# A change to a kernel

A Trainium2 kernel in raw Bass. Each change is traced through the code before it is run; then its result is given, and at the end why.

## The inputs

The reference program's inputs, by name, type and shape:

~~~text
r_dense_x: float32 [2048, 128]
ids: int32 [2048, 26]
tbl_0: float32 [12500, 128]
tbl_1: float32 [1250, 128]
tbl_2: float32 [12500, 128]
tbl_3: float32 [125000, 128]
tbl_4: float32 [12500, 128]
tbl_5: float32 [12500, 128]
tbl_6: float32 [1000, 128]
tbl_7: float32 [12500, 128]
tbl_8: float32 [1000, 128]
tbl_9: float32 [1250, 128]
tbl_10: float32 [12500, 128]
tbl_11: float32 [1000, 128]
tbl_12: float32 [1000, 128]
tbl_13: float32 [1000, 128]
tbl_14: float32 [1000, 128]
tbl_15: float32 [1250, 128]
tbl_16: float32 [1250, 128]
tbl_17: float32 [1250, 128]
tbl_18: float32 [1250, 128]
tbl_19: float32 [1250, 128]
tbl_20: float32 [1250, 128]
tbl_21: float32 [1000, 128]
tbl_22: float32 [1000, 128]
tbl_23: float32 [1250, 128]
tbl_24: float32 [1000, 128]
tbl_25: float32 [1000, 128]
W_top1: float32 [479, 512]
b_top1: float32 [512]
W_top2: float32 [512, 256]
b_top2: float32 [256]
W_top3: float32 [256, 1]
~~~

## The kernel

This version passes the check below.

~~~python
from contextlib import ExitStack
import numpy as np
import concourse.bass as bass
from concourse import mybir
from concourse.alu_op_type import AluOpType as ALU
ACT = mybir.ActivationFunctionType
F32 = mybir.dt.float32
F32R = mybir.dt.float32r
I32 = mybir.dt.int32
P = 128
B = 2048
D = 128
F = 26
TILES = B // P
CT = 2
CHUNKS = TILES // CT
CS = CT * P
Q = 32
QUADS = P // Q
ONE_HOT = [6, 8, 11, 12, 13, 14, 21, 22]
GATHERED = [f for f in range(F) if f not in ONE_HOT]
NO, NG = len(ONE_HOT), len(GATHERED)
ROWS = 1000
KT = 8
RP = ROWS // KT
DENSE = 26
ORDER = GATHERED + [DENSE] + ONE_HOT
NF = F + 1
NROW = NG + 1
GROUP = 4
GROUPS = [list(range(g, min(g + GROUP, NROW))) for g in range(0, NROW, GROUP)]
NGR = len(GROUPS)
GS = NF - 1
PK = (NF - 1) // 2
PAIRS = PK * NF
ZT = [(s, min(P, PAIRS - s)) for s in range(0, PAIRS, P)]
H1, H2 = 512, 256
T1, T2 = H1 // P, H2 // P
OH_RING = 16
UNITS = NO * KT
TR_USES = NO + CT * NGR
RAWS = 4
PARTS = 16
assert UNITS % OH_RING == 0 and PAIRS == NF * (NF - 1) // 2
def build(nc, t_, out):
    ctx = ExitStack()
    with ctx:
        def sb(name, shape, dt=F32):
            return ctx.enter_context(nc.sbuf_tensor(name, shape, dt))
        def pb(name, shape):
            return ctx.enter_context(nc.psum_tensor(name, shape, F32))
        def sem(name):
            return ctx.enter_context(nc.semaphore(name))
        gather_ids = [sb(f"gather_ids{t}", [P, F], I32) for t in range(CT)]
        rows = [sb(f"rows{t}", [P, NROW, D]) for t in range(CT)]
        xt = [sb(f"xt{t}", [P, P, NF]) for t in range(CT)]
        dense_t = [sb(f"dense_t{t}", [P, P]) for t in range(CT)]
        onehot_ids = sb("onehot_ids", [P, NO, CS], I32)
        ids_from = sb("ids_from", [P, NO, CS])
        onehot = sb("onehot", [P, OH_RING, CS], F32R)
        raw = [sb(f"raw{i}", [P, KT, D]) for i in range(RAWS)]
        table = sb("table", [P, NO, 2, KT, D], F32R)
        first_i = sb("first_i", [P, 1], I32)
        first = sb("first", [P, 1])
        ident = sb("ident", [P, P])
        lower = sb("lower", [P, PK, PK])
        zs = sb("zs", [P, GS, Q])
        packed = sb("packed", [P, PK, NF])
        zt = sb("zt", [P, len(ZT), P])
        h1 = sb("h1", [P, T1, P])
        h2 = sb("h2", [P, T2, P])
        w1 = sb("w1", [P, len(ZT) + 1, H1])
        w2 = sb("w2", [P, T1, H2])
        cols = sb("cols", [P, T1 + T2 + T2])
        y = sb("y", [P, TILES])
        ps_tr = [pb(f"ps_tr{i}", [P, 512]) for i in range(2)]
        ps_gram = [pb(f"ps_gram{t}", [P, Q, Q]) for t in range(CT)]
        ps_zt = pb("ps_zt", [P, 512])
        ps_mlp = pb("ps_mlp", [P, 512])
        ps_y = ps_zt[:, len(ZT) * P:len(ZT) * P + 1]
        s_gids = [sem(f"s_gids{t}") for t in range(CT)]
        s_oids = sem("s_oids")
        s_from = sem("s_from")
        s_dense = [sem(f"s_dense{t}") for t in range(CT)]
        s_rows = [[sem(f"s_rows{t}_{g}") for g in range(NGR)] for t in range(CT)]
        s_raw = [sem(f"s_raw{i}") for i in range(RAWS)]
        s_w = sem("s_w")
        s_cols = sem("s_cols")
        s_out = sem("s_out")
        s_ident = sem("s_ident")
        s_const = sem("s_const")
        s_first = sem("s_first")
        s_high = sem("s_high")
        s_low = sem("s_low")
        s_unit = sem("s_unit")
        s_unit_used = sem("s_unit_used")
        s_tr = sem("s_tr")
        s_evac = sem("s_evac")
        s_gram = sem("s_gram")
        s_zero = sem("s_zero")
        s_zs = sem("s_zs")
        s_pack1 = sem("s_pack1")
        s_packed = sem("s_packed")
        s_ztps = sem("s_ztps")
        s_zt = sem("s_zt")
        s_h1ps = sem("s_h1ps")
        s_h1 = sem("s_h1")
        s_h2ps = sem("s_h2ps")
        s_h2 = sem("s_h2")
        s_yps = sem("s_yps")
        s_y = sem("s_y")
        s_carrier = {e: sem(f"s_carrier_{e}") for e in ("dve", "pool", "sp")}
        dense_v = t_["r_dense_x"].rearrange("(p t) d -> p t d", t=TILES)
        ids_v = t_["ids"].rearrange("(p t) f -> p t f", t=TILES)
        def use_of_table(c, j):
            return j if isinstance(c, int) and c == 0 else (c * TR_USES) + (NGR + j)
        def use_of_group(c, t, g):
            return NO + g if t == 0 else (c * TR_USES) + (NO + t * NGR + g)
        def table_bank(c, j):
            return ps_tr[use_of_table(0 if isinstance(c, int) and c == 0 else 2, j) % 2]
        def group_bank(t, g):
            return ps_tr[use_of_group(0, t, g) % 2]
        groups = [f"T{g}" for g in range(NGR)]
        rest = " ".join(groups[4:])
        AFTER_LOOKUP = f"Z T0 3 L1 T1 4 T2 L2 2 T3 L3 3 {rest} 4".split()
        AFTER_GRAM = f"2 T0 2 T1 3 Z 1 T2 2 L1 T3 3 L2 {rest} 2 L3 1".split()
        LAST = f"T0 T1 Z T2 L1 T3 L2 L3 {rest}".split()
        def schedule(t, mlp, turn):
            order = AFTER_GRAM if t else AFTER_LOOKUP
            return [w for w in order if w.isdigit() or (turn if w[0] == "T" else mlp)]
        def tile_of(c, t, what):
            if what[0] == "T":
                return c, t + 1, int(what[1:])
            return (c, t - 1) if t > 0 else (c - 1, CT - 1)
        def row_copies(c, t, g):
            return ((c + t // CT) + 1) * (16 * len([r for r in GROUPS[g] if r < NG]))
        block = ctx.enter_context(nc.Block())
        @block.sync
        def _(sp):
            def load_gather_ids(c, t):
                sp.dma_start(gather_ids[t][:, :], ids_v[:, bass.ds(c * CT + t, 1), :].rearrange("p o f -> p (o f)")
                             ).then_inc(s_gids[t], 16)
            def load_dense(c, t):
                sp.dma_start(rows[t][:, NG, :], dense_v[:, bass.ds(c * CT + t, 1), :].rearrange("p o d -> p (o d)")
                             ).then_inc(s_dense[t], 16)
            def load_onehot_ids(c):
                sp.dma_start(onehot_ids[:, :, :].rearrange("p a s -> p (a s)"),
                             t_["ids_onehot"][bass.ds(c, 1), :].to_broadcast([P, NO * CS])).then_inc(s_oids, 16)
            def ahead(c):
                for t in range(CT):
                    for g in range(NGR):
                        n = len([r for r in GROUPS[g] if r < NG])
                        if n:
                            sp.wait_ge(s_rows[t][g], (c + 1) * (16 * n))
                            sp.sem_inc(s_carrier["sp"], 1)
                    load_gather_ids(c + 1, t)
                    if t == 0:
                        sp.wait_ge(s_from, c + 1)
                        sp.sem_inc(s_carrier["sp"], 1)
                        load_onehot_ids(c + 1)
                    sp.wait_ge(s_tr, (c * CT + (t + 1)) * NGR)
                    sp.sem_inc(s_carrier["sp"], 1)
                    load_dense(c + 1, t)
            for t in range(CT):
                load_gather_ids(0, t)
            for j, f in enumerate(ONE_HOT):
                if j >= RAWS:
                    sp.wait_ge(s_low, j - RAWS + 1)
                sp.dma_start(raw[j % RAWS][0:RP, :, :], t_[f"tbl_{f}"].rearrange("(p k) d -> p k d", k=KT)
                             ).then_inc(s_raw[j % RAWS], 16)
                if j == 0:
                    load_onehot_ids(0)
                    sp.dma_start(cols[:, :], t_["cols"]).then_inc(s_cols, 16)
            for t in range(CT):
                load_dense(0, t)
            full = sum(n == P for _, n in ZT)
            sp.dma_start(w1[:, 0:full, :], t_["w1"][0:full * P, :].rearrange("(k p) n -> p k n", p=P)).then_inc(s_w, 16)
            sp.dma_start(w1[0:ZT[-1][1], full, :], t_["w1"][full * P:PAIRS, :]).then_inc(s_w, 16)
            sp.dma_start(w1[:, len(ZT), :], t_["w1"][PAIRS:PAIRS + D, :]).then_inc(s_w, 16)
            sp.dma_start(w2[:, :, :], t_["W_top2"].rearrange("(k p) n -> p k n", p=P)).then_inc(s_w, 16)
            ahead(0)
            with sp.Fori(1, CHUNKS - 1) as c:
                ahead(c)
            sp.wait_ge(s_y, TILES)
            sp.dma_start(out.rearrange("(p t) o -> p (t o)", t=TILES), y[:, :]).then_inc(s_out, 16)
            sp.wait_ge(s_out, 16)
        @block.gpsimd
        def _(pool):
            def gather(c):
                for t in range(CT):
                    pool.wait_ge(s_gids[t], (c + 1) * 16)
                    if not isinstance(c, int) or c > 0:
                        pool.wait_ge(s_tr, ((c - 1) * CT + (t + 1)) * NGR)
                    pool.sem_inc(s_carrier["pool"], 1)
                    for r, f in enumerate(GATHERED):
                        pool.indirect_dma_start(
                            rows[t][:, r, :], None, t_[f"tbl_{f}"],
                            bass.IndirectOffsetOnAxis(ap=gather_ids[t][:, f:f + 1], axis=0)
                        ).then_inc(s_rows[t][r // GROUP], 16)
            pool.iota(first_i[:, :], pattern=[[0, 1]], base=0, channel_multiplier=-KT).then_inc(s_const, 1)
            pool.memset(ident[:, :], 0.0).then_inc(s_ident, 1)
            pool.memset(lower[:, :, :], 1.0).then_inc(s_const, 1)
            pool.wait_ge(s_ident, 1)
            pool.affine_select(out=ident[:, :], in_=ident[:, :], compare_op=ALU.not_equal, fill=1.0,
                               base=0, pattern=[[-1, P]], channel_multiplier=1).then_inc(s_ident, 1)
            pool.wait_ge(s_const, 2)
            pool.affine_select(out=lower[:, :, :], in_=lower[:, :, :], compare_op=ALU.is_gt, fill=0.0,
                               base=1, pattern=[[1, PK], [-1, PK]], channel_multiplier=0).then_inc(s_const, 1)
            gather(0)
            with pool.Fori(1, CHUNKS) as c:
                gather(c)
        @block.vector
        def _(dve):
            def make_units(c, lo, hi):
                for u in range(lo, hi):
                    j, k = divmod(u, KT)
                    if not isinstance(c, int) or c > 0:
                        dve.wait_ge(s_unit_used, (c - 1) * UNITS + (UNITS + u - OH_RING + 1))
                    elif u >= OH_RING:
                        dve.wait_ge(s_unit_used, u - OH_RING + 1)
                    nc.vector.tensor_scalar(onehot[0:RP, u % OH_RING, :], ids_from[0:RP, j, :],
                                            float(k), None, ALU.is_equal).then_inc(s_unit, 1)
            def units_start(c):
                dve.wait_ge(s_from, c + 1)
                make_units(c, 0, OH_RING)
            def pack(c, t):
                dve.wait_ge(s_gram, c * CT + (t + 1))
                nc.vector.transpose(zs[:, :, :], ps_gram[t][:, :, 0:GS].rearrange("p s g -> p g s")).then_inc(s_zs, 1)
                dve.wait_ge(s_zs, c * CT + (t + 1))
                if t > 0 or not isinstance(c, int) or c > 0:
                    dve.wait_ge(s_ztps, c * CT + t)
                nc.vector.tensor_copy(packed[:, :, :], zs[:, GS - 1:GS - 1 - PK:-1, NF - 1::-1][:, :, 0:NF]
                                      ).then_inc(s_pack1, 1)
                dve.wait_ge(s_pack1, c * CT + (t + 1))
                dve.sem_inc(s_carrier["dve"], 1)
                nc.vector.copy_predicated(packed[:, :, 0:PK], lower[:, :, :].bitcast(I32), zs[:, 0:PK, 0:PK]
                                          ).then_inc(s_packed, 1)
            for t in range(CT):
                nc.vector.memset(ps_gram[t][:, :, :], 0.0).then_inc(s_zero, 1)
            dve.wait_ge(s_const, 1)
            nc.vector.tensor_copy(first[:, :], first_i[:, :]).then_inc(s_first, 1)
            for j in range(NO):
                dve.wait_ge(s_high, j + 1)
                nc.vector.tensor_tensor(table[0:RP, j, 1, :, :], raw[j % RAWS][0:RP, :, :],
                                        table[0:RP, j, 0, :, :].bitcast(F32), ALU.subtract).then_inc(s_low, 1)
                if j == 0:
                    dve.wait_ge(s_from, 1)
                make_units(0, j * KT, (j + 1) * KT)
            dve.wait_ge(s_const, 3)
            pack(0, 0)
            units_start(1)
            def chunk(c):
                pack(c - 1, CT - 1)
                make_units(c, OH_RING, UNITS)
                for t in range(CT - 1):
                    pack(c, t)
            with dve.Fori(1, CHUNKS - 1) as c:
                chunk(c)
                units_start(c + 1)
            chunk(CHUNKS - 1)
            pack(CHUNKS - 1, CT - 1)
        @block.scalar
        def _(act):
            def evac_table(c, j):
                act.wait_ge(s_unit_used, c * UNITS + (j + 1) * KT)
                if j == 0 and (not isinstance(c, int) or c > 0):
                    act.wait_ge(s_gram, c * CT)
                for t in range(CT):
                    i = nc.scalar.copy(xt[t][:, :, NROW + j], table_bank(c, j)[:, t * P:(t + 1) * P])
                i.then_inc(s_evac, 1)
            def evac_tables(c):
                for j in range(NO):
                    evac_table(c, j)
            def shift_ids(c):
                act.wait_ge(s_oids, (c + 1) * 16)
                if not isinstance(c, int) or c > 0:
                    act.wait_ge(s_unit, c * UNITS)
                nc.scalar.activation(ids_from[0:RP, :, :], onehot_ids[0:RP, :, :], ACT.Identity,
                                     bias=first[0:RP, :]).then_inc(s_from, 1)
            def evac_group(c, t, g):
                act.wait_ge(s_tr, (c * CT + t) * NGR + (g + 1))
                if g == 0 and (t >= CT or not isinstance(c, int) or c > 0):
                    act.wait_ge(s_gram, c * CT + (t - CT + 1))
                n, a = len(GROUPS[g]), GROUPS[g][0]
                bank, x = group_bank(t, g), xt[t % CT]
                if NG in GROUPS[g]:
                    k = GROUPS[g].index(NG)
                    nc.scalar.copy(dense_t[t % CT][:, :], bank[:, k * P:(k + 1) * P])
                nc.scalar.copy(x[:, :, a:a + n].rearrange("p s f -> p f s"),
                               bank[:, 0:n * P].rearrange("p (f s) -> p f s", f=n)).then_inc(s_evac, 1)
            def evac_zt(c, t):
                act.wait_ge(s_ztps, c * CT + (t + 1))
                full = sum(n == P for _, n in ZT)
                nc.scalar.copy(zt[:, 0:full, :].rearrange("p k s -> p (k s)"), ps_zt[:, 0:full * P])
                nc.scalar.copy(zt[0:ZT[-1][1], full, :], ps_zt[0:ZT[-1][1], full * P:(full + 1) * P]).then_inc(s_zt, 1)
            def relu1(c, t):
                act.wait_ge(s_h1ps, c * CT + (t + 1))
                for j in range(T1):
                    i = nc.scalar.activation(h1[:, j, :], ps_mlp[:, j * P:(j + 1) * P], ACT.Relu,
                                             bias=cols[:, j:j + 1])
                i.then_inc(s_h1, 1)
            def relu2(c, t):
                act.wait_ge(s_h2ps, c * CT + (t + 1))
                for j in range(T2):
                    i = nc.scalar.activation(h2[:, j, :], ps_mlp[:, j * P:(j + 1) * P], ACT.Relu,
                                             bias=cols[:, T1 + j:T1 + j + 1])
                i.then_inc(s_h2, 1)
            def keep_y(c, t):
                act.wait_ge(s_yps, c * CT + (t + 1))
                nc.scalar.copy(y[:, bass.ds(c * CT + t, 1)], ps_y).then_inc(s_y, 1)
            work = {"Z": evac_zt, "L1": relu1, "L2": relu2, "L3": keep_y, "T": evac_group}
            def do(c, t, what):
                work[what.rstrip("01234") if what[0] == "T" else what](*tile_of(c, t, what))
            def step(c, t, mlp=True, turn=True):
                for what in schedule(t, mlp, turn):
                    if not what.isdigit():
                        do(c, t, what)
            def high(j):
                act.wait_ge(s_raw[j % RAWS], 16 * (j // RAWS + 1))
                nc.scalar.copy(table[0:RP, j, 0, :, :], raw[j % RAWS][0:RP, :, :]).then_inc(s_high, 1)
            high(0)
            act.wait_ge(s_first, 1)
            shift_ids(0)
            for j in range(1, min(RAWS, NO)):
                high(j)
            act.wait_ge(s_cols, 16)
            for j in range(NO):
                evac_table(0, j)
                if j + RAWS < NO:
                    high(j + RAWS)
            for g in range(NGR):
                evac_group(0, 0, g)
            step(0, 0, mlp=False)
            shift_ids(1)
            step(0, 1)
            with act.Fori(1, CHUNKS - 1) as c:
                evac_tables(c)
                step(c, 0)
                shift_ids(c + 1)
                step(c, 1)
            evac_tables(CHUNKS - 1)
            step(CHUNKS - 1, 0, turn=False)
            for what in LAST:
                do(CHUNKS - 1, 0 if what[0] == "T" else 1, what)
            for what in ("Z", "L1", "L2", "L3"):
                work[what](CHUNKS - 1, CT - 1)
        @block.tensor
        def _(pe):
            def bank_free(use):
                if not isinstance(use, int) or use >= 2:
                    pe.wait_ge(s_evac, use - 1)
            def lookup(c):
                for j in range(NO):
                    bank_free(use_of_table(c, j))
                    for k in range(KT):
                        pe.wait_ge(s_unit, c * UNITS + (j * KT + k + 1))
                        if isinstance(c, int) and c == 0 and k == 0:
                            pe.wait_ge(s_low, j + 1)
                        for part in range(2):
                            i = nc.tensor.matmul(table_bank(c, j)[:, 0:CS], table[0:RP, j, part, k, :],
                                                 onehot[0:RP, (j * KT + k) % OH_RING, :],
                                                 start=(k == 0 and part == 0), stop=(k == KT - 1 and part == 1))
                        i.then_inc(s_unit_used, 1)
            def turn(c, t, g):
                bank_free(use_of_group(c, t, g))
                if any(r < NG for r in GROUPS[g]):
                    pe.wait_ge(s_rows[t % CT][g], row_copies(c, t, g))
                if NG in GROUPS[g]:
                    pe.wait_ge(s_dense[t % CT], ((c + t // CT) + 1) * 16)
                for k, r in enumerate(GROUPS[g]):
                    i = nc.tensor.transpose(group_bank(t, g)[:, k * P:(k + 1) * P], rows[t % CT][:, r, :], ident[:, :])
                i.then_inc(s_tr, 1)
            def gram(c, t, lo, hi):
                if lo == 0:
                    pe.wait_ge(s_evac, use_of_group(c, t + 1, 0))
                    if not isinstance(c, int) or c > 0:
                        pe.wait_ge(s_zs, (c - 1) * CT + (t + 1))
                    else:
                        pe.wait_ge(s_zero, CT)
                for s in range(lo, hi):
                    for q in range(QUADS):
                        i = nc.tensor.matmul(ps_gram[t][q * Q:q * Q + GS, s, 0:GS], xt[t][:, q * Q + s, 0:GS],
                                             xt[t][:, q * Q + s, 1:NF], start=True, stop=True)
                if hi == Q:
                    i.then_inc(s_gram, 1)
            def turn_pairs(c, t):
                pe.wait_ge(s_packed, c * CT + (t + 1))
                if t > 0 or not isinstance(c, int) or c > 0:
                    pe.wait_ge(s_y, c * CT + t)
                flat = packed[:, :, :].rearrange("p k i -> p (k i)")
                for k, (a, n) in enumerate(ZT):
                    i = nc.tensor.transpose(ps_zt[0:n, k * P:(k + 1) * P], flat[:, a:a + n], ident[:, :])
                i.then_inc(s_ztps, 1)
            def layer1(c, t):
                pe.wait_ge(s_zt, c * CT + (t + 1))
                if t > 0 or not isinstance(c, int) or c > 0:
                    pe.wait_ge(s_h2, c * CT + t)
                else:
                    pe.wait_ge(s_w, 16 * 4)
                for j in range(T1):
                    for k in range(len(ZT) + 1):
                        n = ZT[k][1] if k < len(ZT) else D
                        x = zt[0:n, k, :] if k < len(ZT) else dense_t[t][:, :]
                        i = nc.tensor.matmul(ps_mlp[:, j * P:(j + 1) * P], w1[0:n, k, j * P:(j + 1) * P], x,
                                             start=(k == 0), stop=(k == len(ZT)))
                i.then_inc(s_h1ps, 1)
            def layer2(c, t):
                pe.wait_ge(s_h1, c * CT + (t + 1))
                for j in range(T2):
                    for k in range(T1):
                        i = nc.tensor.matmul(ps_mlp[:, j * P:(j + 1) * P], w2[:, k, j * P:(j + 1) * P], h1[:, k, :],
                                             start=(k == 0), stop=(k == T1 - 1))
                i.then_inc(s_h2ps, 1)
            def layer3(c, t):
                pe.wait_ge(s_h2, c * CT + (t + 1))
                for k in range(T2):
                    i = nc.tensor.matmul(ps_y, h2[:, k, :], cols[:, T1 + T2 + k:T1 + T2 + k + 1],
                                         start=(k == 0), stop=(k == T2 - 1))
                i.then_inc(s_yps, 1)
            work = {"Z": turn_pairs, "L1": layer1, "L2": layer2, "L3": layer3, "T": turn}
            def do(c, t, what):
                work[what.rstrip("01234") if what[0] == "T" else what](*tile_of(c, t, what))
            def step(c, t, mlp=True, turn=True):
                done = 0
                for what in schedule(t, mlp, turn):
                    if what.isdigit():
                        gram(c, t, done, done + int(what) * (Q // PARTS))
                        done += int(what) * (Q // PARTS)
                    else:
                        do(c, t, what)
                assert done == Q
            pe.wait_ge(s_ident, 2)
            pe.wait_ge(s_cols, 16)
            lookup(0)
            for g in range(NGR):
                turn(0, 0, g)
            step(0, 0, mlp=False)
            step(0, 1)
            with pe.Fori(1, CHUNKS - 1) as c:
                lookup(c)
                step(c, 0)
                step(c, 1)
            lookup(CHUNKS - 1)
            step(CHUNKS - 1, 0, turn=False)
            for what in LAST:
                do(CHUNKS - 1, 0 if what[0] == "T" else 1, what)
            gram(CHUNKS - 1, 1, 0, Q)
            for what in ("Z", "L1", "L2", "L3"):
                work[what](CHUNKS - 1, CT - 1)
def pair_row(a, b):
    f, g = min(a, b), max(a, b)
    return f * NF - f * (f + 1) // 2 + (g - f - 1)
def kernel(**inputs):
    import concourse.bacc as bacc
    from concourse.bass_utils import run_bass_kernel_spmd
    nc = bacc.Bacc("TRN2", target_bir_lowering=False, num_devices=1)
    x = {name: np.ascontiguousarray(a) for name, a in inputs.items()}
    slots = [(i, k) if i < k else (NF - 1 - i, NF - k) for k in range(1, PK + 1) for i in range(NF)]
    perm = [pair_row(ORDER[f], ORDER[g]) for f, g in slots] + list(range(PAIRS, PAIRS + D))
    arrays = {name: x[name] for name in ["r_dense_x", "ids", "W_top2"] + [f"tbl_{f}" for f in range(F)]}
    arrays["w1"] = x["W_top1"][perm]
    arrays["cols"] = np.ascontiguousarray(np.concatenate(
        [x["b_top1"].reshape(T1, P), x["b_top2"].reshape(T2, P), x["W_top3"].reshape(T2, P)]).T)
    ids = x["ids"].reshape(P, CHUNKS, CT, F)[:, :, :, ONE_HOT]
    arrays["ids_onehot"] = np.ascontiguousarray(ids.transpose(1, 3, 2, 0)).reshape(CHUNKS, NO * CS)
    t_ = {n: nc.dram_tensor(f"in_{n}", a.shape, mybir.dt.from_np(a.dtype), kind="ExternalInput").ap()
          for n, a in arrays.items()}
    out = nc.dram_tensor("out_y", (B, 1), F32, kind="ExternalOutput").ap()
    build(nc, t_, out)
    r = run_bass_kernel_spmd(nc, [{f"in_{n}": a for n, a in arrays.items()}], core_ids=[0])
    return r.results[0]["out_y"]
~~~

## The check

Each version is built for the chip and then run in the instruction-level simulator with its race detector on. The run must end, and the outputs must be finite and agree with the reference within bounds. A version can fail by a data race, a semaphore race, a deadlock, NaN or inf, wrong values, a read of memory that it has not written, or a refusal by the build. The simulator fills memory that was never written with NaN and refuses most reads of bytes that still belong to an earlier tile.

## Change 1, to the kernel above

~~~diff
--- before.py
+++ after.py
@@ -39,8 +39,10 @@
 OH_RING = 16
 UNITS = NO * KT
 TR_USES = NO + CT * NGR
-RAWS = 4
-PARTS = 16
+RAWS = 2
+SETS = 2
+SS = P // SETS
+BLOCK = 64
 assert UNITS % OH_RING == 0 and PAIRS == NF * (NF - 1) // 2
 def build(nc, t_, out):
     ctx = ExitStack()
@@ -53,9 +55,8 @@
             return ctx.enter_context(nc.semaphore(name))
         gather_ids = [sb(f"gather_ids{t}", [P, F], I32) for t in range(CT)]
         rows = [sb(f"rows{t}", [P, NROW, D]) for t in range(CT)]
-        xt = [sb(f"xt{t}", [P, P, NF]) for t in range(CT)]
+        xt = [sb(f"xt{t}", [P, P, 2, Q], F32R) for t in range(CT)]
         dense_t = [sb(f"dense_t{t}", [P, P]) for t in range(CT)]
-        onehot_ids = sb("onehot_ids", [P, NO, CS], I32)
         ids_from = sb("ids_from", [P, NO, CS])
         onehot = sb("onehot", [P, OH_RING, CS], F32R)
         raw = [sb(f"raw{i}", [P, KT, D]) for i in range(RAWS)]
@@ -65,7 +66,8 @@
         ident = sb("ident", [P, P])
         lower = sb("lower", [P, PK, PK])
         zs = sb("zs", [P, GS, Q])
-        packed = sb("packed", [P, PK, NF])
+        packed = [sb(f"packed{u}", [P, PK, NF]) for u in range(SETS)]
+        join = sb("join", [P, SS])
         zt = sb("zt", [P, len(ZT), P])
         h1 = sb("h1", [P, T1, P])
         h2 = sb("h2", [P, T2, P])
@@ -74,7 +76,7 @@
         cols = sb("cols", [P, T1 + T2 + T2])
         y = sb("y", [P, TILES])
         ps_tr = [pb(f"ps_tr{i}", [P, 512]) for i in range(2)]
-        ps_gram = [pb(f"ps_gram{t}", [P, Q, Q]) for t in range(CT)]
+        ps_gram = pb("ps_gram", [P, Q, BLOCK])
         ps_zt = pb("ps_zt", [P, 512])
         ps_mlp = pb("ps_mlp", [P, 512])
         ps_y = ps_zt[:, len(ZT) * P:len(ZT) * P + 1]
@@ -96,8 +98,10 @@
         s_unit_used = sem("s_unit_used")
         s_tr = sem("s_tr")
         s_evac = sem("s_evac")
+        s_xlow = sem("s_xlow")
+        s_join = sem("s_join")
+        s_pad = sem("s_pad")
         s_gram = sem("s_gram")
-        s_zero = sem("s_zero")
         s_zs = sem("s_zs")
         s_pack1 = sem("s_pack1")
         s_packed = sem("s_packed")
@@ -110,6 +114,9 @@
         s_yps = sem("s_yps")
         s_y = sem("s_y")
         s_carrier = {e: sem(f"s_carrier_{e}") for e in ("dve", "pool", "sp")}
+        def xt_group(t, g, part):
+            a, n = GROUPS[g][0], len(GROUPS[g])
+            return xt[t][:, :, part, a:a + n].rearrange("p s f -> p f s")
         dense_v = t_["r_dense_x"].rearrange("(p t) d -> p t d", t=TILES)
         ids_v = t_["ids"].rearrange("(p t) f -> p t f", t=TILES)
         def use_of_table(c, j):
@@ -122,15 +129,18 @@
             return ps_tr[use_of_group(0, t, g) % 2]
         groups = [f"T{g}" for g in range(NGR)]
         rest = " ".join(groups[4:])
-        AFTER_LOOKUP = f"Z T0 3 L1 T1 4 T2 L2 2 T3 L3 3 {rest} 4".split()
-        AFTER_GRAM = f"2 T0 2 T1 3 Z 1 T2 2 L1 T3 3 L2 {rest} 2 L3 1".split()
+        AFTER_LOOKUP = f"Z T0 G0 L1 T1 G1 T2 L2 T3 {rest} L3".split()
+        AFTER_GRAM = f"G0 T0 Z T1 L1 T2 U G1 T3 L2 {rest} L3".split()
         LAST = f"T0 T1 Z T2 L1 T3 L2 L3 {rest}".split()
         def schedule(t, mlp, turn):
             order = AFTER_GRAM if t else AFTER_LOOKUP
-            return [w for w in order if w.isdigit() or (turn if w[0] == "T" else mlp)]
+            asked = {"T": turn, "U": turn, "G": True}
+            return [w for w in order if asked.get(w[0], mlp)]
         def tile_of(c, t, what):
-            if what[0] == "T":
-                return c, t + 1, int(what[1:])
+            if what[0] in "TG":
+                return c, t + (what[0] == "T"), int(what[1:])
+            if what == "U":
+                return c + 1,
             return (c, t - 1) if t > 0 else (c - 1, CT - 1)
         def row_copies(c, t, g):
             return ((c + t // CT) + 1) * (16 * len([r for r in GROUPS[g] if r < NG]))
@@ -144,7 +154,7 @@
                 sp.dma_start(rows[t][:, NG, :], dense_v[:, bass.ds(c * CT + t, 1), :].rearrange("p o d -> p (o d)")
                              ).then_inc(s_dense[t], 16)
             def load_onehot_ids(c):
-                sp.dma_start(onehot_ids[:, :, :].rearrange("p a s -> p (a s)"),
+                sp.dma_start(ids_from[:, :, :].bitcast(I32).rearrange("p a s -> p (a s)"),
                              t_["ids_onehot"][bass.ds(c, 1), :].to_broadcast([P, NO * CS])).then_inc(s_oids, 16)
             def ahead(c):
                 for t in range(CT):
@@ -155,7 +165,7 @@
                             sp.sem_inc(s_carrier["sp"], 1)
                     load_gather_ids(c + 1, t)
                     if t == 0:
-                        sp.wait_ge(s_from, c + 1)
+                        sp.wait_ge(s_unit, (c + 1) * UNITS)
                         sp.sem_inc(s_carrier["sp"], 1)
                         load_onehot_ids(c + 1)
                     sp.wait_ge(s_tr, (c * CT + (t + 1)) * NGR)
@@ -223,22 +233,42 @@
             def units_start(c):
                 dve.wait_ge(s_from, c + 1)
                 make_units(c, 0, OH_RING)
-            def pack(c, t):
-                dve.wait_ge(s_gram, c * CT + (t + 1))
-                nc.vector.transpose(zs[:, :, :], ps_gram[t][:, :, 0:GS].rearrange("p s g -> p g s")).then_inc(s_zs, 1)
-                dve.wait_ge(s_zs, c * CT + (t + 1))
+            def pack(c, t, u):
+                n = (c * CT + t) * SETS
+                dve.wait_ge(s_gram, n + (u + 1))
+                for h in range(2):
+                    half = slice(h * BLOCK, (h + 1) * BLOCK)
+                    nc.vector.transpose(zs[half, :, :], ps_gram[half, :, h * GS:(h + 1) * GS].rearrange("p s g -> p g s")
+                                        ).then_inc(s_zs, 1)
+                dve.wait_ge(s_zs, (n + (u + 1)) * 2)
                 if t > 0 or not isinstance(c, int) or c > 0:
                     dve.wait_ge(s_ztps, c * CT + t)
-                nc.vector.tensor_copy(packed[:, :, :], zs[:, GS - 1:GS - 1 - PK:-1, NF - 1::-1][:, :, 0:NF]
+                nc.vector.tensor_copy(packed[u][:, :, :], zs[:, GS - 1:GS - 1 - PK:-1, NF - 1::-1][:, :, 0:NF]
                                       ).then_inc(s_pack1, 1)
-                dve.wait_ge(s_pack1, c * CT + (t + 1))
+                dve.wait_ge(s_pack1, n + (u + 1))
                 dve.sem_inc(s_carrier["dve"], 1)
-                nc.vector.copy_predicated(packed[:, :, 0:PK], lower[:, :, :].bitcast(I32), zs[:, 0:PK, 0:PK]
+                nc.vector.copy_predicated(packed[u][:, :, 0:PK], lower[:, :, :].bitcast(I32), zs[:, 0:PK, 0:PK]
                                           ).then_inc(s_packed, 1)
+            def low_group(c, t, g):
+                dve.wait_ge(s_evac, use_of_group(c, t, g) + 1)
+                n = len(GROUPS[g])
+                nc.vector.tensor_tensor(xt_group(t % CT, g, 1),
+                                        group_bank(t, g)[:, 0:n * P].rearrange("p (f s) -> p f s", f=n),
+                                        xt_group(t % CT, g, 0).bitcast(F32), ALU.subtract).then_inc(s_xlow, 1)
+            work = {"G": pack, "T": low_group, "U": units_start}
+            def step(c, t, turn=True):
+                for what in schedule(t, False, turn):
+                    work[what[0]](*tile_of(c, t, what))
             for t in range(CT):
-                nc.vector.memset(ps_gram[t][:, :, :], 0.0).then_inc(s_zero, 1)
+                nc.vector.memset(xt[t][:, :, :, NF:Q].bitcast(F32), 0.0).then_inc(s_pad, 1)
             dve.wait_ge(s_const, 1)
             nc.vector.tensor_copy(first[:, :], first_i[:, :]).then_inc(s_first, 1)
+            nc.vector.memset(join[:, :], 0.0).then_inc(s_join, 1)
+            dve.wait_ge(s_join, 1)
+            dve.wait_ge(s_ident, 2)
+            for q in range(QUADS):
+                lanes = slice(q * Q, (q + 1) * Q)
+                nc.vector.tensor_copy(join[lanes, q // 2:SS:2], ident[lanes, lanes]).then_inc(s_join, 1)
             for j in range(NO):
                 dve.wait_ge(s_high, j + 1)
                 nc.vector.tensor_tensor(table[0:RP, j, 1, :, :], raw[j % RAWS][0:RP, :, :],
@@ -246,47 +276,49 @@
                 if j == 0:
                     dve.wait_ge(s_from, 1)
                 make_units(0, j * KT, (j + 1) * KT)
+            for g in range(NGR):
+                low_group(0, 0, g)
             dve.wait_ge(s_const, 3)
-            pack(0, 0)
-            units_start(1)
-            def chunk(c):
-                pack(c - 1, CT - 1)
+            step(0, 0)
+            step(0, 1)
+            with dve.Fori(1, CHUNKS - 1) as c:
                 make_units(c, OH_RING, UNITS)
-                for t in range(CT - 1):
-                    pack(c, t)
-            with dve.Fori(1, CHUNKS - 1) as c:
-                chunk(c)
-                units_start(c + 1)
-            chunk(CHUNKS - 1)
-            pack(CHUNKS - 1, CT - 1)
+                step(c, 0)
+                step(c, 1)
+            make_units(CHUNKS - 1, OH_RING, UNITS)
+            step(CHUNKS - 1, 0, turn=False)
+            for what in LAST:
+                if what[0] == "T":
+                    low_group(*tile_of(CHUNKS - 1, 0, what))
+            for u in range(SETS):
+                pack(CHUNKS - 1, CT - 1, u)
         @block.scalar
         def _(act):
             def evac_table(c, j):
                 act.wait_ge(s_unit_used, c * UNITS + (j + 1) * KT)
                 if j == 0 and (not isinstance(c, int) or c > 0):
-                    act.wait_ge(s_gram, c * CT)
+                    act.wait_ge(s_gram, c * CT * SETS)
                 for t in range(CT):
-                    i = nc.scalar.copy(xt[t][:, :, NROW + j], table_bank(c, j)[:, t * P:(t + 1) * P])
+                    for part in range(2):
+                        i = nc.scalar.copy(xt[t][:, :, part, NROW + j],
+                                           table_bank(c, j)[:, part * CS + t * P:part * CS + (t + 1) * P])
                 i.then_inc(s_evac, 1)
             def evac_tables(c):
                 for j in range(NO):
                     evac_table(c, j)
             def shift_ids(c):
                 act.wait_ge(s_oids, (c + 1) * 16)
-                if not isinstance(c, int) or c > 0:
-                    act.wait_ge(s_unit, c * UNITS)
-                nc.scalar.activation(ids_from[0:RP, :, :], onehot_ids[0:RP, :, :], ACT.Identity,
+                nc.scalar.activation(ids_from[0:RP, :, :], ids_from[0:RP, :, :].bitcast(I32), ACT.Identity,
                                      bias=first[0:RP, :]).then_inc(s_from, 1)
             def evac_group(c, t, g):
                 act.wait_ge(s_tr, (c * CT + t) * NGR + (g + 1))
                 if g == 0 and (t >= CT or not isinstance(c, int) or c > 0):
-                    act.wait_ge(s_gram, c * CT + (t - CT + 1))
-                n, a = len(GROUPS[g]), GROUPS[g][0]
-                bank, x = group_bank(t, g), xt[t % CT]
+                    act.wait_ge(s_gram, (c * CT + (t - CT + 1)) * SETS)
+                n, bank = len(GROUPS[g]), group_bank(t, g)
                 if NG in GROUPS[g]:
                     k = GROUPS[g].index(NG)
                     nc.scalar.copy(dense_t[t % CT][:, :], bank[:, k * P:(k + 1) * P])
-                nc.scalar.copy(x[:, :, a:a + n].rearrange("p s f -> p f s"),
+                nc.scalar.copy(xt_group(t % CT, g, 0),
                                bank[:, 0:n * P].rearrange("p (f s) -> p f s", f=n)).then_inc(s_evac, 1)
             def evac_zt(c, t):
                 act.wait_ge(s_ztps, c * CT + (t + 1))
@@ -310,10 +342,10 @@
                 nc.scalar.copy(y[:, bass.ds(c * CT + t, 1)], ps_y).then_inc(s_y, 1)
             work = {"Z": evac_zt, "L1": relu1, "L2": relu2, "L3": keep_y, "T": evac_group}
             def do(c, t, what):
-                work[what.rstrip("01234") if what[0] == "T" else what](*tile_of(c, t, what))
+                work[what[0] if what[0] in "TG" else what](*tile_of(c, t, what))
             def step(c, t, mlp=True, turn=True):
                 for what in schedule(t, mlp, turn):
-                    if not what.isdigit():
+                    if what[0] not in "GU":
                         do(c, t, what)
             def high(j):
                 act.wait_ge(s_raw[j % RAWS], 16 * (j // RAWS + 1))
@@ -352,17 +384,22 @@
             def lookup(c):
                 for j in range(NO):
                     bank_free(use_of_table(c, j))
+                    if j < 2 and (not isinstance(c, int) or c > 0):
+                        pe.wait_ge(s_xlow, c * CT * NGR + (NGR - 1 + j))
                     for k in range(KT):
                         pe.wait_ge(s_unit, c * UNITS + (j * KT + k + 1))
                         if isinstance(c, int) and c == 0 and k == 0:
                             pe.wait_ge(s_low, j + 1)
                         for part in range(2):
-                            i = nc.tensor.matmul(table_bank(c, j)[:, 0:CS], table[0:RP, j, part, k, :],
-                                                 onehot[0:RP, (j * KT + k) % OH_RING, :],
-                                                 start=(k == 0 and part == 0), stop=(k == KT - 1 and part == 1))
+                            i = nc.tensor.matmul(table_bank(c, j)[:, part * CS:(part + 1) * CS],
+                                                 table[0:RP, j, part, k, :], onehot[0:RP, (j * KT + k) % OH_RING, :],
+                                                 start=(k == 0 and part == 0), stop=(k == KT - 1),
+                                                 skip_group_check=True)
                         i.then_inc(s_unit_used, 1)
             def turn(c, t, g):
                 bank_free(use_of_group(c, t, g))
+                if t > 0 or g >= 2:
+                    pe.wait_ge(s_xlow, (c * CT + t) * NGR + (g - 1))
                 if any(r < NG for r in GROUPS[g]):
                     pe.wait_ge(s_rows[t % CT][g], row_copies(c, t, g))
                 if NG in GROUPS[g]:
@@ -370,26 +407,34 @@
                 for k, r in enumerate(GROUPS[g]):
                     i = nc.tensor.transpose(group_bank(t, g)[:, k * P:(k + 1) * P], rows[t % CT][:, r, :], ident[:, :])
                 i.then_inc(s_tr, 1)
-            def gram(c, t, lo, hi):
-                if lo == 0:
-                    pe.wait_ge(s_evac, use_of_group(c, t + 1, 0))
-                    if not isinstance(c, int) or c > 0:
-                        pe.wait_ge(s_zs, (c - 1) * CT + (t + 1))
-                    else:
-                        pe.wait_ge(s_zero, CT)
-                for s in range(lo, hi):
-                    for q in range(QUADS):
-                        i = nc.tensor.matmul(ps_gram[t][q * Q:q * Q + GS, s, 0:GS], xt[t][:, q * Q + s, 0:GS],
-                                             xt[t][:, q * Q + s, 1:NF], start=True, stop=True)
-                if hi == Q:
-                    i.then_inc(s_gram, 1)
+            def gram(c, t, u):
+                n = (c * CT + t) * SETS
+                if u == 0:
+                    pe.wait_ge(s_xlow, (c * CT + (t + 1)) * NGR)
+                    if t == 0:
+                        pe.wait_ge(s_evac, use_of_group(c, 1, 0))
+                    if isinstance(c, int) and c == 0 and t == 0:
+                        pe.wait_ge(s_pad, CT)
+                if u > 0 or t > 0 or not isinstance(c, int) or c > 0:
+                    pe.wait_ge(s_zs, (n + u) * 2)
+                for k in range(SS // 2):
+                    s0 = u * SS + 2 * k
+                    both = xt[t][:, s0:s0 + 2, :, :].rearrange("p s h f -> p (s h f)")
+                    for part in range(2):
+                        i = nc.tensor.matmul(ps_gram[:, k, 0:2 * GS], both, xt[t][:, s0:s0 + 2, part, 1:NF],
+                                             start=(part == 0), stop=(part == 1))
+                i.then_inc(s_gram, 1)
             def turn_pairs(c, t):
-                pe.wait_ge(s_packed, c * CT + (t + 1))
+                pe.wait_ge(s_packed, (c * CT + (t + 1)) * SETS)
                 if t > 0 or not isinstance(c, int) or c > 0:
                     pe.wait_ge(s_y, c * CT + t)
-                flat = packed[:, :, :].rearrange("p k i -> p (k i)")
-                for k, (a, n) in enumerate(ZT):
-                    i = nc.tensor.transpose(ps_zt[0:n, k * P:(k + 1) * P], flat[:, a:a + n], ident[:, :])
+                else:
+                    pe.wait_ge(s_join, 1 + QUADS)
+                for u in range(SETS):
+                    flat = packed[u][:, :, :].rearrange("p k i -> p (k i)")
+                    for k, (a, n) in enumerate(ZT):
+                        i = nc.tensor.matmul(ps_zt[0:n, k * P + u * SS:k * P + (u + 1) * SS], flat[:, a:a + n],
+                                             join[:, :], start=True, stop=True)
                 i.then_inc(s_ztps, 1)
             def layer1(c, t):
                 pe.wait_ge(s_zt, c * CT + (t + 1))
@@ -417,18 +462,13 @@
                     i = nc.tensor.matmul(ps_y, h2[:, k, :], cols[:, T1 + T2 + k:T1 + T2 + k + 1],
                                          start=(k == 0), stop=(k == T2 - 1))
                 i.then_inc(s_yps, 1)
-            work = {"Z": turn_pairs, "L1": layer1, "L2": layer2, "L3": layer3, "T": turn}
+            work = {"Z": turn_pairs, "L1": layer1, "L2": layer2, "L3": layer3, "T": turn, "G": gram}
             def do(c, t, what):
-                work[what.rstrip("01234") if what[0] == "T" else what](*tile_of(c, t, what))
+                work[what[0] if what[0] in "TG" else what](*tile_of(c, t, what))
             def step(c, t, mlp=True, turn=True):
-                done = 0
                 for what in schedule(t, mlp, turn):
-                    if what.isdigit():
-                        gram(c, t, done, done + int(what) * (Q // PARTS))
-                        done += int(what) * (Q // PARTS)
-                    else:
+                    if what != "U":
                         do(c, t, what)
-                assert done == Q
             pe.wait_ge(s_ident, 2)
             pe.wait_ge(s_cols, 16)
             lookup(0)
@@ -444,7 +484,8 @@
             step(CHUNKS - 1, 0, turn=False)
             for what in LAST:
                 do(CHUNKS - 1, 0 if what[0] == "T" else 1, what)
-            gram(CHUNKS - 1, 1, 0, Q)
+            for u in range(SETS):
+                gram(CHUNKS - 1, CT - 1, u)
             for what in ("Z", "L1", "L2", "L3"):
                 work[what](CHUNKS - 1, CT - 1)
 def pair_row(a, b):
~~~

### Trace

1. The diff, in order.
- Constants: `RAWS` 4→2; `SETS=2`, `SS=64`, `BLOCK=64`; `PARTS` removed.
- Buffers: `xt` becomes `[P,P,2,Q]` F32R; `onehot_ids` removed; `packed` is a list of two; `join` added; `ps_gram` is one `[P,32,64]`.
- Semaphores: `s_xlow`, `s_join`, `s_pad` added, `s_zero` removed.
- Schedules gain G0, G1, U.
- SP: ids land in `ids_from`, behind `s_unit`.
- DVE: `pack` per set, `low_group`, pad memset, `join`, new order.
- ACT: `evac_table` copies two parts; `shift_ids` works in place; `s_gram` waits scaled by `SETS`.
- PE: lookup in two column halves, `s_xlow` waits, `gram` per set, `turn_pairs` by matmul.

2. Space. PSUM: `ps_gram` has 32·64·4 = 8 KiB = 4 banks; with `ps_tr` 2, `ps_zt` 1, `ps_mlp` 1 that makes 8. SBUF bytes per partition: ids 208, rows 19456, xt 65536, dense 1024, ids_from 8192, onehot 16384, raw 8192, table 65536, first 4, ident 512, lower 676, zs 3328, packed 2808, join 256, zt 1536, h1 2048, h2 1024, w1 8192, w2 4096, cols 32, y 64. The sum is 209104. The Trainium skill's SBUF page gives about 208 KiB usable, 212992; it fits by about 3.8 KiB, and small alignment padding does not use that up.

3. Lookup flags. `start=(k == 0 and part == 0)` on columns 0:256, then part 1 on 256:512 with no start. Does part 1 add onto stale data? The Trainium skill's PSUM page says `first_mm` clears bits over the whole 2 KiB bank on the written quadrants, so part 1 at k=0 finds clear bits and overwrites; k=1..7 accumulate. Each half is a separate sum: the rounded-high and low parts of the embedding. `evac_table` reads `part * CS + t * P`, matching.

4. Bank reuse in `ps_tr`, now read by ACT and then DVE. `low_group` waits `s_evac >= use+1`, so ACT has finished with that bank's current use. Uses in chunk 0: tables 0..7, tile 0 at 8..12, tile 1 at 13..17, tile 2 at 18..22; lookup(1) starts at 23. For `turn(0,1,0)`, use 13 follows 11, tile 0's group 3, low count 4; the wait is 5+0-1 = 4. For g=1: use 12, count 5, wait 5. For `lookup(1)` j=0: use 21, count 14, wait 10+4 = 14; j=1: 15. Tile 0 with g<2 follows tables, which only ACT reads and `s_evac` covers. Every ACT/DVE/PE meeting on these banks is ordered.

5. Gram mathematics. `both` is 2 samples × 2 parts × 32 features = 128 weights; the moving operand is 2×26 = 52 columns. Output row (s,h,f), column (s',g). The two accumulated parts give x_h[f]·(x_0+x_1)[g]. `pack` takes rows 0:64 with columns 0:26 and rows 64:128 with 26:52: the diagonal sample blocks. The 32×32 transposes put sample pair k at partition 32q+k, q=(s,h). `join[lanes, q // 2:SS:2]` maps lane k to column 2k+q//2, both h to the same column, so the matmul adds h=0 and h=1. The destination column is k·P+u·64+2k'+s, the right sample. Each output is 52 columns at a 256-byte pitch, eight to a bank, crossing none; the next k's start clears bits only, not data.

6. First writes. Rows f=27..31 of `both` come from the pad memset `xt[t][:, :, :, NF:Q]`, behind `s_pad >= 2`. Features 0..18 high come from `evac_group`, low from `low_group`; 19..26 both from `evac_table`. At c=0, t=0 the waits are `s_xlow >= 5`, `s_evac >= 13`, covering all tables and groups. For t=1, `s_xlow >= 10` implies the evacuations, since each low waited for its own. `join` is zeroed, waited on, filled by four copies after `s_ident >= 2`, and PE waits for 5. All bytes are written before read.

7. Is `ps_gram` overwritten while DVE reads it? `gram` waits `s_zs >= (n+u)*2`, two increments per pack. For (0,0,1): 2. For (0,1,0): n=2, 4. For (7,1,1): (30+1)*2 = 62. Each equals all earlier packs. `packed[u]` is rewritten after `s_ztps >= c*2+t`, the preceding tile's `turn_pairs`. The one `zs` is overwritten by the next pack's transposes after `copy_predicated` reads it on the same in-order engine, a write after a read; by the VectorE page the next op starts after the pipe empties.

8. Reuse of `xt`. Tile 2's `evac_group` g=0 waits `s_gram >= (c*2+1)*2`, both sets of tile 0; `low_group` follows via `s_evac`. Tables at chunk c wait `c*4`, every earlier gram.

9. In-place ids. SP waits `s_unit >= (c+1)*64` before loading c+1. Could units of c+1 fill that count early? `units_start(c+1)` needs `s_from` c+2, which needs this load, so no. ACT's own read and write precede those units through `s_from`, so the removed `s_unit` wait in `shift_ids` is covered by `s_oids`.

10. Start-up with two raws. SP's j=2 waits `s_low` 1. DVE j=2 needs high(2), which follows `evac_table(0,0)`, needing units 0..7 and PE's lookup j=0; those need only j=0 data. Raw 0 is refilled after its subtract, which followed ACT's read. The chain advances for j=3..7.

11. Deadlock in the steady loop. DVE step(c,1): G0 T0 T1 T2 U G1 T3 T4; PE: G0 T0 Z T1 L1 T2 G1 T3 L2 T4 L3. DVE's G0 waits on `s_ztps` from PE's Z, which comes after T0 only; that T0 needs lows of tile 1, done. PE's T2 needs low T0, T3 needs low T1, both before U. U needs `shift_ids(c+1)`, which ACT issues before step(c,1), and SP's load, which needs units of c, made before step(c,0). At the end DVE does packs (7,0), then lows (7,1), then packs (7,1), as PE does. No cycle.

12. Operand legality. `low_group` has one PSUM and one SBUF input, so no double PSUM read and no quadrant mismatch. Half transposes start at 0 and 64. The F32R moving operand begins at element 1, a multiple of 4 bytes; 26 is even. The pad is memset through an F32 view of an F32R tensor; the values are exact zeros, and the Trainium skill does not say whether a builder objects.

13. Weighing. No ordering or arithmetic fault appears. The riskiest new access is DVE's second read of the `ps_tr` banks, closed by `pe.wait_ge(s_xlow, (c * CT + t) * NGR + (g - 1))` and its lookup counterpart. What remains open is builder acceptance of the F32R operands. The forecast is a pass.

Verdict before the run: it passes the check (chance of passing: 76 in 100).

### Result

The version failed with a data race.

~~~text
RaceCondition: Single-core race (core 0)
WRITE(zs) without proper synchronization with prior op READ(zs) which is DVE instruction #90, but this WRITE is only synchronized with DVE instructions through #89.
Prior Instruction I-610 : DVE CopyPredicated out=[dt.float32@packed0_set:[[351, 128], [27, 13], [1, 13]]] in=[dt.int32@lower_set:[[169, 128], [1, 169]], dt.float32@zs_set:[[832, 128], [32, 13], [1, 13]]]  update:S[s_packed]++1
Current Instruction I-614 : DVE StreamTranspose wait:S[s_gram]>=2 out=[dt.float32@zs_set:[[832, 64], [1, 832]]] in=[dt.float32@ps_gram_set:[[2048, 64], [1, 26], [64, 32]]]  update:S[s_zs]++1
~~~

## Trying a fix

The message names `copy_predicated` of `pack(0, 0, 0)`, DVE #90, reading `zs`, and the first half transpose of `pack(0, 0, 1)`, behind `s_gram` at 2, writing it. The wait on `s_pack1` orders DVE only through #89, the `tensor_copy`. `gram(0, 0, 1)` waits for `s_zs` at 2, raised before #90, so its `s_gram` does not order that read. Previously, `turn_pairs` waited for `s_packed` before the next tile's last gram part, which raised `s_gram`. Splitting `pack` and `gram` into sets removed that link between sets. Step 7's in-order argument is no completion guarantee. Every pack except the first must await the `n + u` earlier predicated copies before writing `zs`; a wait in `pack` covers the boundaries between sets and between tiles.

~~~diff
--- before.py
+++ after.py
@@ -236,4 +236,6 @@
             def pack(c, t, u):
                 n = (c * CT + t) * SETS
+                if u > 0 or t > 0 or not isinstance(c, int) or c > 0:
+                    dve.wait_ge(s_packed, n + u)
                 dve.wait_ge(s_gram, n + (u + 1))
                 for h in range(2):
~~~

Exactly `n + u` predicated copies precede each pack, so the wait covers every earlier read of `zs` before either half transpose. Those copies are already issued on DVE and need nothing from the waiting pack, so no deadlock arises. No storage is added, and later `s_packed` increments now follow the earlier ones explicitly. The remaining risk is a fault hidden by this early stop, such as an F32R value error or another race; the other recounted buffer handovers hold. Chance of passing: 85 in 100.

The patched version passed the check.

The run confirms the wait: the race is gone and no other fault shows; the patched version was not run on a chip. The patch cures the fault by waiting for the last reader of `zs`. Not every pack needed it: for example, for the first pack of an even tile after chunk 0 it repeats order that `Z`, ahead of `G0` in `AFTER_LOOKUP`, already gives through PE, and for `pack(7, 1, 0)` order that the `Z` in `LAST`, ahead of the final grams, gives. It gives up any overlap of a predicated copy with the next pack's transposes, and keeps the whole change.

## Why change 1 failed

The rule comes from the message: a write after a read, both on VectorE, needs a wait or an explicit drain that covers the reader's completion. Before the change that order came through PE, since each transpose waited for a gram whose last matmuls followed `turn_pairs` of the preceding tile.

For the chip, the skill's model suggests that this pair is ordered. The VectorE page says the next op does not start until the pipe empties, unless it is not held, and its measured hazards are reads after writes. By its model `low_group(0, 1, 1)`, which runs between the pair, is held: it reads PSUM from quadrant 0, while the last PSUM read, the second half transpose of `pack(0, 0, 0)`, started in quadrant 2. A held instruction starts only when every earlier Vector instruction has finished. The page says that no vendor document describes this model. Not run on a chip.

The trace in hindsight. Step 7 went wrong. It saw the exact pair and closed it with "the next op starts after the pipe empties". That sentence of the page is qualified by instructions that are not held, and the same page calls the DRAIN no data-visibility fence. The check is a race detector that asks, for such a pair, for a wait or an explicit drain. Step 13's "No ordering or arithmetic fault appears" rests on this and is false for the ordering.

The printed code showed the contrast: `pack` waits on `s_zs` and `s_pack1` between neighbouring DVE instructions, but on nothing that the last reader of `zs` raises. Following `s_packed` to its one waiter, `turn_pairs`, would have shown that it waits for both sets of a tile, and so cannot order the first set's read before the second set's write.

Step 2 counts only one of the two `[P, 1]` tensors `first_i` and `first`; the sum is 209108, and the conclusion that it fits stands.

To carry over. When a change splits one pass over a scratch buffer into several, check that the next pass's first write waits, directly or through another engine, on a semaphore that the last reader or a later compute instruction of its engine increments, or comes after an explicit drain, even when both are VectorE instructions.
